# A change to a kernel

A Trainium2 kernel in raw Bass. Each change is traced through the code before it is run; then its result is given, and at the end why.

## The inputs

From the reference program:

~~~python
kernel_name = 'mk_perceiver_d2_seqx_r8_82b5a5'
~~~

The reference program's inputs, by name, type and shape:

~~~text
x: float32 [2, 128, 128]
ctx_1024: float32 [2, 2048, 128]
fside_BxSxS2_0: float32 [2, 128, 2048]
mask_1xSxS2_if1: int32 [1, 128, 2048]
mask_BxSxS2_ik1: int32 [2, 128, 2048]
L0_xattn_Wq: float32 [128, 128]
L0_xattn_bq: float32 [128]
L0_xattn_Wk: float32 [128, 128]
L0_xattn_bk: float32 [128]
L0_xattn_Wv: float32 [128, 128]
L0_xattn_bv: float32 [128]
L0_xattn_Wo: float32 [128, 128]
L0_xattn_bo: float32 [128]
L0_attn_W_write: float32 [128, 128]
L0_attn_W_read: float32 [128, 128]
L0_attn_decay: float32 []
L0_attn_log_alpha: float32 []
L0_ffn_w_gate: float32 [8, 128]
L0_ffn_w_fc: float32 [8, 64, 128]
L0_ffn_w_proj: float32 [8, 128, 64]
L1_xattn_wq_k: float32 [128, 128]
L1_xattn_wq_b: float32 [128]
L1_xattn_wk_k: float32 [128, 128]
L1_xattn_wk_b: float32 [128]
L1_xattn_wv_k: float32 [128, 128]
L1_xattn_wv_b: float32 [128]
L1_xattn_wo_k: float32 [128, 128]
L1_xattn_wo_b: float32 [128]
L1_attn_W_qkv: float32 [384, 128]
L1_attn_b_qkv: float32 [384]
L1_ffn_norm_g: float32 [128]
L1_ffn_norm_b: float32 [128]
L1_ffn_slot_g: float32 [128]
L1_ffn_slot_b: float32 [128]
L1_ffn_scale: float32 [1]
L1_ffn_slot_embeds: float32 [16, 64, 128]
L1_ffn_Wg: float32 [16, 128, 256]
L1_ffn_bg: float32 [16, 256]
L1_ffn_Wu: float32 [16, 128, 256]
L1_ffn_bu: float32 [16, 256]
L1_ffn_Wd: float32 [16, 256, 128]
L1_ffn_bd: float32 [16, 128]
~~~

## The kernel

This version passes the check below. Parts that the changes do not touch are left out, as marked.

~~~python
from contextlib import ExitStack
import concourse.bass as bass
from concourse import mybir
ALU = mybir.AluOpType
ACT = mybir.ActivationFunctionType
AX_X = mybir.AxisListType.X
F32 = mybir.dt.float32
BF16 = mybir.dt.bfloat16
I32 = mybir.dt.int32
B, N, D, T = 2, 128, 128, 2048
C = T // 128
HALF = T // 2
HEADS, DH = 16, 8
PARTS = 3
ROWS = PARTS * PARTS * DH
E0, I0 = 8, 64
E1, SLOTS, F1 = 16, 64, 256
# ... lines 18 to 22 left out
ITEMS = B * HEADS
# ... lines 24 to 30 stand in the diff
THIRD = (("wq1", 128), ("wo1", 128), ("wo1_b_rows", 128), ("wqkv_t", 384), ("bv_rows", 128), ("future", 128),
# ... lines 32 to 38 stand in the diff
mask1_ready s0_psum s0_masked s0_args s0_exp pt0_psum pt0_ready o0_psum o0_ready y0_psum x_ready
# ... lines 40 to 43 left out
scores_psum scores_masked exp_ready pt_psum pt_copied pg_dve pg_pool pv_psum heads_copied heads_psum
# ... lines 45 to 51 stand in the diff
    views, at = {}, 0
    for name, n in names:
        views[name] = packed[:, at:at + n]
        at += n
    return views
def build(nc, a, out, k_dram, q_dram):
    with ExitStack() as ctx:
        def sb(name, shape, dt=F32):
# ... lines 60 to 69 stand in the diff
        ctx_t = sb("ctx_t", [128, B, T])
# ... lines 71 to 73 left out
        k_parts = sb("k_parts", [128, PARTS, B, T], BF16)
        keys = sb("keys", [ROWS, RING, T], BF16)
        queries = sb("queries", [ROWS, HEADS, B * N], BF16)
        v = sb("v", [128, B, C, D])
        lg = sb("lg", [128, 2, T])
# ... lines 79 to 84 stand in the diff
        wg = ctx_t[:, :, :].rearrange("p b t -> p (b t)").rearrange("p (e f) -> p e f", e=E1)
# ... lines 86 to 91 left out
        xn = sb("xn", [128, B, D])
# ... lines 93 to 99 left out
        t0 = sb("t0", [128, B * N])
# ... lines 101 to 107 stand in the diff
        rowc = cols[:, 16:18]
        bqbk = cols[:, 18:19]
        alpha, lgam, e1col = cols[:, 19:20], cols[:, 20:21], cols[:, 21:22]
# ... lines 111 to 117 stand in the diff
        router = sb("router", [128, 8, B * E0])
        versus = sb("versus", [128, 3, B * E0 * E0])
        ps = ctx.enter_context(nc.psum_tensor("ps", [128, 8, 512], F32))
        def wide(slot):
            return ps[:, 2 * slot:2 * slot + 2, :].rearrange("p a n -> p (a n)")
        combine = lg[:, 0, :].rearrange("p (e b n) -> p e b n", e=E1, b=B)
        combine_t = lg[:, 1, :].rearrange("p (e n) -> p e n", e=E1)
        dispatch_t = pg[:, 0, :].rearrange("p (k n) -> p k n", k=16)
        dispatch = pg[:, 1, :].rearrange("p (b n) -> p b n", b=B)
        slots_t = mask1[:, 0, :].rearrange("p (e b n) -> p e b n", e=E1, b=B)
# ... lines 128 to 134 left out
        xt2 = xnt[:, :, 1:N + 1]
# ... lines 136 to 170 stand in the diff
            sp.dma_start(wu, a["wu"]).then_inc(s["wu_in"], 16)
            sp.dma_start(wd, a["wd"]).then_inc(s["wd_in"], 16)
            sp.dma_start(bd, a["bd"]).then_inc(s["bd_in"], 16)
            for i in range(RING, ITEMS):
                sp.wait_ge(s["scores_psum"], 2 * (i - RING) + 2)
                load_keys(i)
            sp.wait_ge(s["out_ready"], 2)
            sp.dma_start(out.rearrange("b n d -> n b d"), x[4]).then_inc(s["out_saved"], 16)
            sp.wait_ge(s["out_saved"], 16)
        @block.gpsimd
        def _(pool):
            chain = [0]
            def link(ins):
                chain[0] += 1
                ins.then_inc(s["pool_chain"], 1)
                pool.wait_ge(s["pool_chain"], chain[0])
            def inverse_root(k, n=B):
                pool.wait_ge(s["var_ready"], k + 1)
                pool.tensor_tensor(rstd[:, 0:n], ve[:, 0:n], minus_half[:, 0:n], ALU.pow).then_inc(s["rstd_ready"], 1)
# ... lines 190 to 193 left out
            def split(kb):
                b, half = kb // 2, kb % 2
                part = [k_parts[:, p, b, half * HALF:(half + 1) * HALF] for p in range(PARTS)]
                rest = k_full[:, kb % 2, :]
                pool.wait_ge(s["kp_copied"], kb + 1)
                link(pool.tensor_tensor(rest, rest, part[0], ALU.subtract))
# ... lines 200 to 215 stand in the diff
                    pool.wait_ge(s["pt_copied"], 2 * i + n + 1)
                    if n == 0 and i >= 2:
                        pool.wait_ge(s["pv_psum"], i - 1)
                    g = g_t[:, i // HEADS].rearrange("p c n -> p (c n)")[:, q * 512:(q + 1) * 512]
                    pool.tensor_tensor(pg[:, i % 2, q * 512:(q + 1) * 512], pc[:, n, :], g, ALU.mult)\
                        .then_inc(s["pg_pool"], 1)
# ... lines 222 to 224 left out
        def _(act):
            act.wait_ge(s["first_in"], 16)
            act.activation(e1col, w["decay"], ACT.Exp, scale=-1.0).then_inc(s["decay_exp"], 1)
            act.activation(alpha, w["log_alpha"], ACT.Exp).then_inc(s["decay_exp"], 1)
# ... lines 229 to 241 stand in the diff
                if kb >= 2:
                    act.wait_ge(s["k_parts"], kb - 1)
                act.activation(k_full[:, kb % 2, :], wide(kb % 2), ACT.Identity, bias=w["wk1_b"])
                act.activation(k_parts[:, 0, b, half * HALF:(half + 1) * HALF], wide(kb % 2), ACT.Identity,
                               bias=w["wk1_b"]).then_inc(s["kp_copied"], 1)
            act.wait_ge(s["logits_max"], 1)
            act.activation(router[:, 2, :], router[:, 1, :], ACT.Exp).then_inc(s["router_exp"], 1)
            act.wait_ge(s["h0_psum"], 1)
# ... lines 250 to 291 stand in the diff
                    act.wait_ge(s["hmid_ready"], 2 * (e - 1))
                for k in range(2):
                    act.activation(gate_h[:, e % 2, k, :], ps[:, 4 + e % 2, k * 128:(k + 1) * 128], ACT.Gelu,
                                   bias=w["bg"][:, 2 * e + k:2 * e + k + 1]).then_inc(s["gate_ready"], 1)
        @block.vector
        def _(dve):
            chain = [0]
            def link(ins):
                chain[0] += 1
                ins.then_inc(s["dve_chain"], 1)
                dve.wait_ge(s["dve_chain"], chain[0])
            norms = [0]
            def normalise(xin, xout, k, n=B):
                for b in range(n):
                    link(dve.bn_stats(stats[:, b, :], xin[:, b, :]))
                    link(dve.bn_aggr(mv[:, b, :], stats[:, b, :]))
                dve.tensor_scalar(ve[:, 0:n], mv[:, 0:n, 1:2].rearrange("p b o -> p (b o)"), EPS, None, ALU.add)\
                   .then_inc(s["var_ready"], 1)
                dve.wait_ge(s["rstd_ready"], k + 1)
                for b in range(n):
                    ins = dve.tensor_scalar(xout[:, b, :], xin[:, b, :], mv[:, b, 0:1], rstd[:, b:b + 1],
                                            ALU.subtract, ALU.mult)
                    if n == B:
                        ins.then_inc(s["xn_ready"], 1)
                    else:
                        ins.then_inc(s["se_ready"], 1)
# ... lines 318 to 327 stand in the diff
            keep_transpose(0)
            dve.wait_ge(s["decay_exp"], 1)
            dve.tensor_scalar(e1col, e1col, 1.0, None, ALU.add).then_inc(s["decay_one"], 1)
# ... lines 331 to 336 left out
            link(dve.tensor_tensor(xb[:, :, :], x[0], w["bo_rows"].unsqueeze(1).to_broadcast([128, B, D]), ALU.add))
# ... lines 338 to 355 left out
                dve.tensor_tensor(bias0[:, o], m0c[:, o], f, ALU.mult).then_inc(s["s0_args"], 1)
# ... lines 357 to 373 left out
            def keep_values(vb):
                b, half = vb // 2, vb % 2
                dve.wait_ge(s["vp_psum"], vb + 1)
                dve.tensor_tensor(v[:, b, half * 8:half * 8 + 8, :], wide(vb % 2).rearrange("p (c d) -> p c d", c=8),
                                  w["wv1_b_rows"].unsqueeze(1).to_broadcast([128, 8, D]), ALU.add)\
                   .then_inc(s["v_ready"], 1)
            dve.wait_ge(s["v0_psum"], 1)
            dve.tensor_copy(t0[:, :], ps[:, 7, 0:256]).then_inc(s["v0_ready"], 1)
# ... lines 382 to 403 stand in the diff
                return t.rearrange("p (b e) -> p b e", b=B)
# ... lines 405 to 409 left out
            dve.tensor_tensor(by_batch(shifted), by_batch(l), over_rest(top), ALU.subtract).then_inc(s["logits_max"], 1)
# ... lines 411 to 420 left out
            link(dve.scalar_tensor_tensor(out=wts, in0=rank, scalar=1.5, in1=ex, op0=ALU.is_lt, op1=ALU.mult))
# ... lines 422 to 438 stand in the diff
            link(dve.tensor_scalar(t0[:, :], ps[:, 5, 0:256], w["wq1_b"], -S1_SCALE, ALU.add, ALU.mult))
            link(dve.tensor_copy(q_split[:, 0, :], t0[:, :]))
# ... lines 441 to 446 stand in the diff
                   .then_inc(s["set_ready"], 1)
# ... lines 448 to 460 stand in the diff
            def by_group(i, n):
                q = 2 * n
                dve.wait_ge(s["pt_psum"], 4 * i + q + 1)
                if n == 0 and i >= 2:
                    dve.wait_ge(s["pv_psum"], i - 1)
# ... lines 466 to 482 stand in the diff
            dve.wait_ge(s["wo_psum"], 1)
# ... lines 484 to 488 left out
            dve.tensor_scalar(t0[:, :], ps[:, 7, 0:256], w["bq_self"], -S0_SCALE, ALU.add, ALU.mult).then_inc(s["q2_ready"], 1)
            dve.wait_ge(s["v2_psum"], 1)
            dve.tensor_tensor(t2[:, :].rearrange("p (b n) -> p b n", b=B), ps[:, 3, 0:256].rearrange("p (b n) -> p b n", b=B),
                              w["bv_rows"].unsqueeze(1).to_broadcast([128, B, D]), ALU.add).then_inc(s["v2_ready"], 1)
            dve.wait_ge(s["cs_psum"], 1)
            for b in range(B):
                dve.tensor_tensor_reduce(lg[:, 0, b * N:(b + 1) * N], ps[:, 4, b * N:(b + 1) * N], w["future"], 1.0, FAR,
                                         ALU.add, ALU.min, m2[:, b:b + 1]).then_inc(s["cs_masked"], 1)
# ... lines 497 to 505 left out
            dve.tensor_scalar(t0[:, :], ps[:, 6, 0:256], w["norm_g"], w["norm_b"], ALU.mult, ALU.add).then_inc(s["xft_ready"], 1)
# ... lines 507 to 532 stand in the diff
                    dve.wait_ge(s["y_psum"], e - 1)
                dve.tensor_tensor(eo[:, e % 2, :], ps[:, 2 + e % 2, 0:128], bd[:, e, :], ALU.add).then_inc(s["eo_ready"], 1)
            dve.wait_ge(s["bd_in"], 16)
# ... lines 536 to 552 left out
        def _(pe):
            mm, tp = pe.matmul, pe.transpose
# ... lines 555 to 585 left out
            def project_keys(kb):
                b, half = kb // 2, kb % 2
                if kb < 2:
                    pe.wait_ge(s["s0_masked"], 3 + kb)
                else:
                    pe.wait_ge(s["kp_copied"], kb - 1)
                for n in range(2):
                    ins = mm(ps[:, 2 * half + n, :], w["wk1"],
                             ctx_t[:, b, half * HALF + n * 512:half * HALF + (n + 1) * 512], start=True, stop=True)
                ins.then_inc(s["kp_psum"], 1)
            def project_values(vb):
                b, half = vb // 2, vb % 2
                if vb < 2:
                    pe.wait_ge(s["kp_copied"], 3 + vb)
                else:
                    pe.wait_ge(s["v_ready"], vb - 1)
                for c in range(8):
                    t = (half * 8 + c) * 128
                    ins = mm(ps[:, 2 * half + c // 4, (c % 4) * 128:(c % 4 + 1) * 128], ctx_t[:, b, t:t + 128], w["wv1"],
                             start=True, stop=True)
# ... lines 606 to 612 stand in the diff
                for q in range(4):
# ... lines 614 to 616 left out
                    for n in range(4):
# ... lines 618 to 625 stand in the diff
                    ins = mm(ps[:, 6, b * N:(b + 1) * N], ctx_r[:, b, c, :], pg[:, b, c * 128:(c + 1) * 128],
                             start=(c == 0), stop=(c == C - 1))
                ins.then_inc(s["o0_psum"], 1)
# ... lines 629 to 635 stand in the diff
                ins = mm(ps[:, 7, b * N:(b + 1) * N], xt(b), w["ww_t"], start=True, stop=True)
            ins.then_inc(s["v0_psum"], 1)
# ... lines 638 to 655 stand in the diff
                ins = mm(ps[:, 7, b * E0:(b + 1) * E0], xt(b), w["wgate_t"], start=True, stop=True)
            ins.then_inc(s["rl_psum"], 1)
# ... lines 658 to 664 stand in the diff
                    at = b * 512 + k * 128
# ... lines 666 to 673 left out
            transpose_rows(3, 6)
# ... lines 675 to 689 stand in the diff
                    at = half * HALF + n * 512
                    ins = mm(ps[:, 2 * half + n, :], queries[:, h, b * N:(b + 1) * N], keys[:, i % RING, at:at + 512],
# ... lines 692 to 747 stand in the diff
            ins.then_inc(s["att_psum"], 1)
# ... lines 749 to 754 left out
            mm(ps[:, 7, 0:256], w["wqkv_t"][:, 0:128], xt2, start=True, stop=True).then_inc(s["q2_psum"], 1)
            mm(ps[:, 5, 0:256], w["wqkv_t"][:, 128:256], xt2, start=True, stop=True).then_inc(s["k2_psum"], 1)
# ... lines 757 to 774 left out
            pe.wait_ge(s["xft_ready"], 1)
# ... lines 776 to 802 stand in the diff
                    pe.wait_ge(s["gate_ready"], 2 * (e - 1))
# ... lines 804 to 838 left out
def kernel(**inputs):
# ... lines 840 to 843 left out
    def rows(vector):
# ... lines 845 to 850 stand in the diff
    select = np.zeros((128, 4, DH), f)
# ... lines 852 to 855 left out
    qkv_b = i["L1_attn_b_qkv"]
    parts = {
# ... lines 858 to 865 left out
# ... lines 866 to 882 stand in the diff
# ... lines 883 to 892 left out
    for name, array in arrays.items():
# ... lines 894 to 900 stand in the diff
    return r.results[0]["out_0"]
~~~

## The check

Each version is built for the chip and then run in the instruction-level simulator with its race detector on. The run must end, and the outputs must be finite and agree with the reference within bounds. A version can fail by a data race, a semaphore race, a deadlock, NaN or inf, wrong values, a read of memory that it has not written, or a refusal by the build. The simulator fills memory that was never written with NaN and refuses most reads of bytes that still belong to an earlier tile.

## Change 1, to the kernel above

~~~diff
--- before.py
+++ after.py
@@ -24,7 +24,8 @@
 RING = 4
 S0_SCALE = float(D) ** -0.5
 S1_SCALE = float(DH) ** -0.5
-FIRST = (("ident", 128), ("x", B * D), ("wq_t", 128), ("wk_t", 128), ("wv_t", 128), ("wo", 128), ("bo_rows", 128),
+START = (("ident", 128), ("x", B * D))
+FIRST = (("wq_t", 128), ("wk_t", 128), ("wv_t", 128), ("wo", 128), ("bo_rows", 128),
          ("bq", 1), ("bk", 1), ("bv", 1), ("decay", 1), ("log_alpha", 1), ("wk1_b", 1))
 SECOND = (("wk1", 128), ("wv1", 128), ("wv1_b_rows", 128), ("steps", 128), ("causal", 128), ("ww_t", 128), ("wr_t", 128),
           ("wgate_t", E0), ("lower", E0 * E0), ("wfc_t", E0 * I0), ("wproj_t", E0 * I0))
@@ -32,7 +33,7 @@
          ("select", 4 * DH), ("norm_g_rows", 128), ("norm_b_rows", 128), ("bg", 2 * E1), ("bu", 2 * E1),
          ("wq1_b", 1), ("bq_self", 1), ("bk_self", 1), ("norm_g", 1), ("norm_b", 1), ("slot_g", 1), ("slot_b", 1), ("scale", 1))
 SIGNALS = """
-first_in second_in third_in ctxt_in0 ctxt_in1 ctxr_in mask0_in mask1_in g_in slots_in wg_in wu_in wd_in bd_in
+start_in first_in second_in third_in ctxt_in0 ctxt_in1 ctxr_in mask0_in mask1_in g_in slots_in wg_in wu_in wd_in bd_in
 ones_set dve_chain pool_chain
 var_ready rstd_ready xn_ready xnt_psum xnt_ready
 fold_src fold_psum fold_ready qp_psum qp_ready row_psum xb_ready
@@ -45,7 +46,7 @@
 at_ready att_psum att_ready wo_psum
 q2_psum k2_psum v2_psum q2_ready k2_ready v2_ready cs_psum cs_masked cs_exp pst_psum pst_ready ys_psum
 se_rstd se_ready se_psum set_ready xf_ready xft_ready
-ln_psum ln_max combine_exp ls_psum ls_shift dispatch_exp dispatch_ready dt_psum dt_dve dt_act ct_psum ct_dve ct_act
+ln_psum ln_max combine_exp ls_psum ls_max dispatch_exp dispatch_ready dt_psum dt_dve ct_psum ct_dve ct_act
 sl_psum sl_dve sl_act g_psum u_psum gate_ready hmid_ready eo_psum eo_ready y_psum out_ready out_saved
 """.split()
 def columns(packed, names):
@@ -60,10 +61,11 @@
             return ctx.enter_context(nc.sbuf_tensor(name, shape, dt))
         s = {name: ctx.enter_context(nc.semaphore(name)) for name in SIGNALS}
         keys_in = [s[f"keys_in{i}"] for i in range(RING)]
+        start = sb("start", [128, sum(n for _, n in START)])
         first = sb("first", [128, sum(n for _, n in FIRST)])
-        second = sb("second", [128, sum(n for _, n in SECOND)])
+        second = sb("second", [128, T])
         third = sb("third", [128, sum(n for _, n in THIRD)])
-        w = {**columns(first, FIRST), **columns(second, SECOND), **columns(third, THIRD)}
+        w = {**columns(start, START), **columns(first, FIRST), **columns(second, SECOND), **columns(third, THIRD)}
         ident = w["ident"]
         ones = sb("ones", [128, 128])
         minus_half = sb("minus_half", [128, 8])
@@ -79,6 +81,7 @@
         pg = sb("pg", [128, 2, T])
         pc = sb("pc", [128, 2, 512])
         se_t = sb("se_t", [128, NS])
+        ring = [lg[:, 0, :], lg[:, 1, :], second[:, :]]
         mask0 = g_t[:, 1].rearrange("p c n -> p (c n)")
         k_full = g_t[:, 0].rearrange("p (u c) n -> p u (c n)", u=2)
         se = pc[:, :, :].rearrange("p a (k d) -> p (a k) d", d=D)
@@ -101,7 +104,7 @@
         t1 = sb("t1", [128, B * N])
         t2 = sb("t2", [128, B * N])
         q_split = sb("q_split", [128, PARTS, B * N], BF16)
-        heads_sb = sb("heads_sb", [128, 512])
+        heads_sb = sb("heads_sb", [128, 256])
         cols = sb("cols", [128, 96])
         m0 = cols[:, 0:4]
         flag, nflag, bias0, m0c, den0, rinv0 = (cols[:, 4 + 2 * i:6 + 2 * i] for i in range(6))
@@ -111,7 +114,7 @@
         m2, den2, rinv2 = cols[:, 22:24], cols[:, 24:26], cols[:, 26:28]
         m_c, den_c, rinv_c = cols[:, 28:30], cols[:, 30:32], cols[:, 32:34]
         sg, sbias = cols[:, 34:35], cols[:, 35:36]
-        mn = cols[:, 36:40]
+        mn = cols[:, 72:78]
         d_max, d_sum = cols[:, 40:56], cols[:, 56:72]
         den1 = sb("den1", [128, ITEMS])
         rinv1 = sb("rinv1", [128, ITEMS])
@@ -136,35 +139,36 @@
         block = ctx.enter_context(nc.Block())
         @block.sync
         def _(sp):
+            sp.dma_start(start[:, :], a["start"]).then_inc(s["start_in"], 16)
             sp.dma_start(first[:, :], a["first"]).then_inc(s["first_in"], 16)
             sp.dma_start(ctx_t[:, 0, :], a["ctx_t"][:, 0, :]).then_inc(s["ctxt_in0"], 16)
             sp.dma_start(mask0.bitcast(I32), a["mask0"]).then_inc(s["mask0_in"], 16)
             sp.dma_start(ctx_t[:, 1, :], a["ctx_t"][:, 1, :]).then_inc(s["ctxt_in1"], 16)
-            sp.dma_start(second[:, :], a["second"]).then_inc(s["second_in"], 16)
+            sp.dma_start(second[:, 0:sum(n for _, n in SECOND)], a["second"]).then_inc(s["second_in"], 16)
             sp.dma_start(ctx_r[:, :, :, :], a["ctx_r"]).then_inc(s["ctxr_in"], 16)
             sp.dma_start(se, a["slots"]).then_inc(s["slots_in"], 16)
             sp.dma_start(third[:, :], a["third"]).then_inc(s["third_in"], 16)
             sp.dma_start(mask1[:, :, :].bitcast(I32), a["mask1"]).then_inc(s["mask1_in"], 16)
             for b in range(B):
                 sp.wait_ge(s["k_parts"], 2 * b + 2)
-                sp.dma_start(k_dram[b].rearrange("a r t -> r a t"), k_parts[:, :, b, :]).then_inc(s["k_saved"], 16)
+                for p in range(PARTS):
+                    sp.dma_start(k_dram[b, :, p], k_parts[:, p, b, :]).then_inc(s["k_saved"], 16)
             sp.wait_ge(s["s0_masked"], 4)
             sp.dma_start(g_t[:, :, :, :], a["g_t"]).then_inc(s["g_in"], 16)
             def load_keys(i):
                 b, h = i // HEADS, i % HEADS
-                for r in range(PARTS):
-                    sp.dma_start(keys[24 * r:24 * r + 24, i % RING, :], k_dram[b, :, DH * h:DH * h + DH, :])\
-                      .then_inc(keys_in[i % RING], 16)
-            sp.wait_ge(s["k_saved"], 32)
+                sp.dma_start(keys[:, i % RING, :], k_dram[b, h].rearrange("p d t -> (p d) t").unsqueeze(0)
+                             .to_broadcast([PARTS, PARTS * DH, T])).then_inc(keys_in[i % RING], 16)
+            sp.wait_ge(s["k_saved"], 16 * B * PARTS)
             for i in range(RING):
                 load_keys(i)
             sp.wait_ge(s["q_parts"], 1)
-            sp.dma_start(q_dram.rearrange("a r n -> r a n"), q_split[:, :, :]).then_inc(s["q_saved"], 16)
+            sp.dma_start(q_dram.rearrange("r p n -> p r n"), q_split[:, :, :]).then_inc(s["q_saved"], 16)
             sp.wait_ge(s["q_saved"], 16)
             for r in range(PARTS):
-                for p in range(PARTS):
-                    sp.dma_start(queries[24 * r + 8 * p:24 * r + 8 * p + 8, :, :],
-                                 q_dram[r].rearrange("(h d) n -> d h n", d=DH)).then_inc(s["queries_in"], 16)
+                sp.dma_start(queries[24 * r:24 * r + 24, :, :],
+                             q_dram[r].rearrange("(d h) n -> d (h n)", d=DH).unsqueeze(0)
+                             .to_broadcast([PARTS, DH, HEADS * B * N])).then_inc(s["queries_in"], 16)
             sp.wait_ge(s["vp_psum"], 4)
             sp.dma_start(wg, a["wg"]).then_inc(s["wg_in"], 16)
             sp.wait_ge(s["o0_psum"], 2)
@@ -200,16 +204,16 @@
                 link(pool.tensor_scalar(part[1], rest, 1.0, 0.0, ALU.mult, ALU.add))
                 pool.tensor_tensor(part[2], rest, part[1], ALU.subtract).then_inc(s["k_parts"], 1)
             split(0)
+            inverse_root(1)
             split(1)
-            inverse_root(1)
+            inverse_root(2)
             split(2)
-            inverse_root(2, 8)
-            split(3)
-            inverse_root(3)
-            inverse_root(4)
             pool.wait_ge(s["mask1_in"], 16)
             pool.tensor_scalar(mask1[:, :, :], mask1[:, :, :].bitcast(I32), -MASKED, MASKED, ALU.mult, ALU.add)\
                 .then_inc(s["mask1_ready"], 1)
+            inverse_root(3)
+            split(3)
+            inverse_root(4, 8)
             pool.wait_ge(s["g_in"], 16)
             for i in range(ITEMS):
                 for n, q in enumerate((1, 3)):
@@ -229,13 +233,13 @@
             act.wait_ge(s["decay_one"], 1)
             act.activation(lgam, e1col, ACT.Ln).then_inc(s["decay_log"], 1)
             act.wait_ge(s["decay_log"], 1)
+            for b in range(B):
+                act.wait_ge(s["s0_args"], b + 1)
+                act.activation(lg[:, b, :], lg[:, b, :], ACT.Exp, bias=bias0[:, b:b + 1], scale=nflag[:, b:b + 1],
+                               accum_out=den0[:, b:b + 1]).then_inc(s["s0_exp"], 1)
             act.wait_ge(s["second_in"], 16)
             act.wait_ge(s["decay_one"], 2)
             act.activation(w["steps"], w["steps"], ACT.Exp, scale=lgam).then_inc(s["decay_log"], 1)
-            for b in range(B):
-                act.wait_ge(s["s0_args"], b + 1)
-                act.activation(lg[:, b, :], lg[:, b, :], ACT.Exp, bias=bias0[:, b:b + 1], scale=nflag[:, b:b + 1],
-                               accum_out=den0[:, b:b + 1]).then_inc(s["s0_exp"], 1)
             for kb in range(4):
                 b, half = kb // 2, kb % 2
                 act.wait_ge(s["kp_psum"], kb + 1)
@@ -250,42 +254,48 @@
             act.activation(hid, ps[:, 4:6, :].rearrange("p a n -> p (a n)"), ACT.Gelu).then_inc(s["gelu0_ready"], 1)
             def exponentials(i):
                 act.wait_ge(s["scores_masked"], 2 * i + 2)
-                act.activation(lg[:, i % 2, :], lg[:, i % 2, :], ACT.Exp, bias=mn[:, 2 * (i % 2) + 1:2 * (i % 2) + 2],
+                act.activation(ring[i % 3], ring[i % 3], ACT.Exp, bias=mn[:, 2 * (i % 3) + 1:2 * (i % 3) + 2],
                                scale=-1.0, accum_out=den1[:, i:i + 1]).then_inc(s["exp_ready"], 1)
+            def copy_quarter(i, n):
+                act.wait_ge(s["pt_psum"], 4 * i + 2 * n + 2)
+                if i > 0:
+                    act.wait_ge(s["pg_pool"], 2 * (i - 1) + n + 1)
+                act.activation(pc[:, n, :], ps[:, 7 if n else 5, :], ACT.Copy).then_inc(s["pt_copied"], 1)
+            def copy_heads(g):
+                act.wait_ge(s["pv_psum"], 2 * g + 2)
+                if g:
+                    act.wait_ge(s["heads_psum"], g)
+                act.activation(heads_sb[:, :], ps[:, 6, 0:256], ACT.Copy).then_inc(s["heads_copied"], 1)
             exponentials(0)
             for i in range(ITEMS):
-                for n in range(2):
-                    act.wait_ge(s["pt_psum"], 4 * i + 2 * n + 2)
-                    if i > 0:
-                        act.wait_ge(s["pg_pool"], 2 * (i - 1) + n + 1)
-                    act.activation(pc[:, n, :], ps[:, 5, :], ACT.Copy).then_inc(s["pt_copied"], 1)
                 if i + 1 < ITEMS:
                     exponentials(i + 1)
-                if i % 4 == 0 and i:
-                    act.wait_ge(s["pv_psum"], i)
-                    act.activation(heads_sb[:, :], ps[:, 6, :], ACT.Copy).then_inc(s["heads_copied"], 1)
-            act.wait_ge(s["pv_psum"], ITEMS)
-            act.wait_ge(s["heads_psum"], ITEMS // 4 - 1)
-            act.activation(heads_sb[:, :], ps[:, 6, :], ACT.Copy).then_inc(s["heads_copied"], 1)
+                copy_quarter(i, 0)
+                if i % 2 and i >= 3:
+                    copy_heads((i - 3) // 2)
+                copy_quarter(i, 1)
+            copy_heads(ITEMS // 2 - 1)
             act.wait_ge(s["k2_psum"], 1)
             act.activation(t1[:, :], ps[:, 5, 0:256], ACT.Identity, bias=w["bk_self"]).then_inc(s["k2_ready"], 1)
             for b in range(B):
                 act.wait_ge(s["cs_masked"], b + 1)
                 act.activation(lg[:, 0, b * N:(b + 1) * N], lg[:, 0, b * N:(b + 1) * N], ACT.Exp, bias=m2[:, b:b + 1],
                                scale=-1.0, accum_out=den2[:, b:b + 1]).then_inc(s["cs_exp"], 1)
+            for g in range(4):
+                act.wait_ge(s["ls_max"], g + 1)
+                for t in range(4 * g, 4 * g + 4):
+                    ins = act.activation(dispatch_t[:, t, :], ps[:, 4 + g, (t % 4) * N:(t % 4 + 1) * N], ACT.Exp,
+                                         bias=d_max[:, t:t + 1], accum_out=d_sum[:, t:t + 1])
+                ins.then_inc(s["dispatch_exp"], 1)
             for b in range(B):
                 act.wait_ge(s["ln_max"], b + 1)
-                act.activation(combine[:, :, b, :], wide(b).rearrange("p (e n) -> p e n", e=E1), ACT.Exp, bias=m_c[:, b:b + 1],
-                               accum_out=den_c[:, b:b + 1]).then_inc(s["combine_exp"], 1)
-            act.wait_ge(s["ls_shift"], 1)
-            act.activation(pg[:, 0, :], pg[:, 0, :], ACT.Exp).then_inc(s["dispatch_exp"], 1)
-            act.wait_ge(s["ct_psum"], 1)
-            act.activation(lg[:, 1, 1024:2048], wide(3), ACT.Copy).then_inc(s["ct_act"], 1)
-            act.wait_ge(s["dt_psum"], 1)
-            act.activation(dispatch[:, 1, :], wide(1), ACT.Copy).then_inc(s["dt_act"], 1)
+                act.activation(combine[:, :, b, :], wide(b).rearrange("p (e n) -> p e n", e=E1), ACT.Exp,
+                               bias=m_c[:, b:b + 1], accum_out=den_c[:, b:b + 1]).then_inc(s["combine_exp"], 1)
             act.wait_ge(s["sl_psum"], 2)
             act.activation(slots_t[:, :, 1, :], wide(1).rearrange("p (e n) -> p e n", e=E1), ACT.Copy)\
                .then_inc(s["sl_act"], 1)
+            act.wait_ge(s["ct_psum"], 2)
+            act.activation(lg[:, 1, 1024:2048], wide(3), ACT.Copy).then_inc(s["ct_act"], 1)
             for e in range(E1):
                 act.wait_ge(s["g_psum"], e + 1)
                 if e >= 2:
@@ -318,10 +328,11 @@
             def keep_transpose(k):
                 dve.wait_ge(s["xnt_psum"], k + 1)
                 dve.tensor_copy(xt2, ps[:, 6, 0:256].rearrange("p (b n) -> p b n", b=B)).then_inc(s["xnt_ready"], 1)
+            dve.wait_ge(s["start_in"], 16)
+            normalise(x[0], xn, 0)
             dve.wait_ge(s["first_in"], 16)
             dve.tensor_tensor(t2[:, 0:1], w["bq"], w["bk"], ALU.mult).then_inc(s["fold_src"], 1)
             dve.tensor_scalar(wob[:, :], w["wo"], w["bv"], None, ALU.mult).then_inc(s["fold_src"], 1)
-            normalise(x[0], xn, 0)
             dve.wait_ge(s["fold_psum"], 1)
             dve.tensor_copy(folds[:, 0:387], ps[:, 7, 0:387]).then_inc(s["fold_ready"], 1)
             dve.wait_ge(s["ones_set"], 2)
@@ -382,22 +393,15 @@
             dve.wait_ge(s["st_psum"], 1)
             dve.tensor_tensor(t1[:, :].rearrange("p (b n) -> p b n", b=B), ps[:, 4, 0:256].rearrange("p (b n) -> p b n", b=B),
                               w["steps"].unsqueeze(1).to_broadcast([128, B, N]), ALU.mult).then_inc(s["sm_ready"], 1)
-            keep_values(0)
             dve.wait_ge(s["rd_psum"], 1)
             dve.tensor_copy(t2[:, :], ps[:, 5, 0:256]).then_inc(s["rd_ready"], 1)
-            keep_values(1)
             dve.wait_ge(s["ro_psum"], 1)
             link(dve.scalar_tensor_tensor(out=xb[:, :, :].rearrange("p b d -> p (b d)"), in0=ps[:, 6, 0:256], scalar=alpha,
                                           in1=xn[:, :, :].rearrange("p b d -> p (b d)"), op0=ALU.mult, op1=ALU.add))
             link(dve.tensor_tensor(x[2][:, :, :], x[1][:, :, :], xb[:, :, :], ALU.add))
-            dve.wait_ge(s["slots_in"], 16)
-            dve.wait_ge(s["third_in"], 16)
-            normalise(se, se, 2, 8)
-            link(dve.tensor_tensor(sg, w["slot_g"], w["scale"], ALU.mult))
-            link(dve.tensor_tensor(sbias, w["slot_b"], w["scale"], ALU.mult))
-            normalise(x[2], xn, 3)
+            normalise(x[2], xn, 2)
             keep_transpose(2)
-            keep_values(2)
+            keep_values(0)
             l, shifted, ex, rank, wts, gates = (router[:, i, :] for i in (0, 1, 2, 3, 4, 5))
             pair, top = router[:, 6, 0:B], router[:, 7, 0:B]
             def by_batch(t):
@@ -422,17 +426,19 @@
             link(dve.tensor_reduce(pair, by_batch(wts), AX_X, ALU.add))
             link(dve.reciprocal(pair, pair))
             link(dve.tensor_tensor(by_batch(gates), by_batch(wts), over_rest(pair), ALU.mult))
+            keep_values(1)
             dve.wait_ge(s["gelu0_ready"], 1)
             dve.tensor_tensor(hid.rearrange("p (g i) -> p g i", i=I0), hid.rearrange("p (g i) -> p g i", i=I0),
                               gates.unsqueeze(2).to_broadcast([128, B * E0, I0]), ALU.mult).then_inc(s["hw_ready"], 1)
-            keep_values(3)
+            keep_values(2)
             for b in range(B):
                 dve.wait_ge(s["ht_psum"], b + 1)
                 dve.tensor_copy(lg[:, 1, b * 512:(b + 1) * 512], ps[:, 6 + b, :]).then_inc(s["ht_ready"], 1)
             dve.wait_ge(s["f0_psum"], 1)
             link(dve.tensor_tensor(x[3][:, :, :].rearrange("p b d -> p (b d)"), ps[:, 4, 0:256],
                                    x[2][:, :, :].rearrange("p b d -> p (b d)"), ALU.add))
-            normalise(x[3], xn, 4)
+            dve.wait_ge(s["third_in"], 16)
+            normalise(x[3], xn, 3)
             keep_transpose(3)
             link(dve.tensor_tensor(xb[:, :, :], x[3][:, :, :], w["wo1_b_rows"].unsqueeze(1).to_broadcast([128, B, D]), ALU.add))
             dve.wait_ge(s["q1_psum"], 1)
@@ -441,6 +447,11 @@
             link(dve.tensor_tensor(t0[:, :], t0[:, :], q_split[:, 0, :], ALU.subtract))
             link(dve.tensor_copy(q_split[:, 1, :], t0[:, :]))
             dve.tensor_tensor(q_split[:, 2, :], t0[:, :], q_split[:, 1, :], ALU.subtract).then_inc(s["q_parts"], 1)
+            keep_values(3)
+            dve.wait_ge(s["slots_in"], 16)
+            normalise(se, se, 4, 8)
+            link(dve.tensor_tensor(sg, w["slot_g"], w["scale"], ALU.mult))
+            link(dve.tensor_tensor(sbias, w["slot_b"], w["scale"], ALU.mult))
             for n in range(2):
                 dve.wait_ge(s["se_psum"], n + 1)
                 dve.tensor_scalar(se_t[:, n * 512:(n + 1) * 512], ps[:, 6 + n, :], sg, sbias, ALU.mult, ALU.add)\
@@ -448,13 +459,13 @@
             dve.wait_ge(s["mask1_ready"], 1)
             dve.wait_ge(s["g_in"], 16)
             def mask_scores(i, half):
-                b, slot = i // HEADS, 2 * (i % 2) + half
+                b, slot = i // HEADS, 2 * (i % 3) + half
                 dve.wait_ge(s["scores_psum"], 2 * i + half + 1)
-                if half == 0 and i >= 2:
-                    dve.wait_ge(s["pt_psum"], 4 * (i - 1))
+                if half == 0 and i >= 3:
+                    dve.wait_ge(s["pt_psum"], 4 * (i - 2))
                 if half:
                     dve.wait_ge(s["scores_masked"], 2 * i + 1)
-                dve.tensor_tensor_reduce(lg[:, i % 2, half * HALF:(half + 1) * HALF], wide(half),
+                dve.tensor_tensor_reduce(ring[i % 3][:, half * HALF:(half + 1) * HALF], wide(half),
                                          mask1[:, b, half * HALF:(half + 1) * HALF], 1.0,
                                          mn[:, slot - 1:slot] if half else FAR, ALU.add, ALU.min, mn[:, slot:slot + 1])\
                    .then_inc(s["scores_masked"], 1)
@@ -466,17 +477,18 @@
                 g = g_t[:, i // HEADS].rearrange("p c n -> p (c n)")[:, q * 512:(q + 1) * 512]
                 dve.tensor_tensor(pg[:, i % 2, q * 512:(q + 1) * 512], ps[:, 4, :], g, ALU.mult)\
                    .then_inc(s["pg_dve"], 1)
-            mask_scores(0, 0)
-            mask_scores(0, 1)
+            for i in range(2):
+                mask_scores(i, 0)
+                mask_scores(i, 1)
             for i in range(ITEMS):
                 for n in range(2):
-                    if i + 1 < ITEMS:
-                        mask_scores(i + 1, n)
+                    if i + 2 < ITEMS:
+                        mask_scores(i + 2, n)
                     by_group(i, n)
             dve.wait_ge(s["exp_ready"], ITEMS)
             link(dve.reciprocal(rinv1[:, :], den1[:, :]))
-            dve.wait_ge(s["heads_psum"], ITEMS // 4)
-            dve.tensor_tensor(t0[:, :].rearrange("p (i d) -> p i d", d=DH), ps[:, 7, 0:256].rearrange("p (i d) -> p i d", d=DH),
+            dve.wait_ge(s["heads_psum"], ITEMS // 2)
+            dve.tensor_tensor(t0[:, :].rearrange("p (i d) -> p i d", d=DH), ps[:, 6, 256:512].rearrange("p (i d) -> p i d", d=DH),
                               rinv1[:, :].unsqueeze(2).to_broadcast([128, ITEMS, DH]), ALU.mult).then_inc(s["at_ready"], 1)
             dve.wait_ge(s["att_psum"], 1)
             dve.tensor_copy(t1[:, :], ps[:, 4, 0:256]).then_inc(s["att_ready"], 1)
@@ -507,26 +519,32 @@
             link(dve.tensor_tensor(xb[:, :, :], xn[:, :, :], w["norm_g_rows"].unsqueeze(1).to_broadcast([128, B, D]), ALU.mult))
             dve.tensor_tensor(xb[:, :, :], xb[:, :, :], w["norm_b_rows"].unsqueeze(1).to_broadcast([128, B, D]), ALU.add)\
                .then_inc(s["xf_ready"], 1)
-            dve.wait_ge(s["ls_psum"], 1)
-            lsp = ps[:, 4:8, :].rearrange("p a (k n) -> p (a k) n", n=N)
-            link(dve.tensor_reduce(d_max, lsp, AX_X, ALU.max))
-            dve.tensor_tensor(dispatch_t, lsp, d_max.unsqueeze(2).to_broadcast([128, 16, N]), ALU.subtract)\
-               .then_inc(s["ls_shift"], 1)
+            for g in range(4):
+                dve.wait_ge(s["ls_psum"], g + 1)
+                dve.tensor_reduce(d_max[:, 4 * g:4 * g + 4], ps[:, 4 + g, :].rearrange("p (t n) -> p t n", n=N), AX_X, ALU.max,
+                                  negate=True).then_inc(s["ls_max"], 1)
             for b in range(B):
                 dve.wait_ge(s["ln_psum"], b + 1)
                 dve.tensor_reduce(m_c[:, b:b + 1], wide(b), AX_X, ALU.max, negate=True).then_inc(s["ln_max"], 1)
-            dve.wait_ge(s["dispatch_exp"], 1)
-            link(dve.tensor_reduce(d_sum, dispatch_t, AX_X, ALU.add))
-            link(dve.reciprocal(d_sum, d_sum))
-            dve.tensor_tensor(dispatch_t, dispatch_t, d_sum.unsqueeze(2).to_broadcast([128, 16, N]), ALU.mult)\
-               .then_inc(s["dispatch_ready"], 1)
+            def keep_dispatch(g):
+                dve.wait_ge(s["dt_psum"], g + 1)
+                dve.tensor_copy(dispatch.rearrange("p b (k n) -> p k b n", n=128)[:, 2 * g:2 * g + 2],
+                                ps[:, 4 + g, :].rearrange("p (k b n) -> p k b n", k=2, b=B)).then_inc(s["dt_dve"], 1)
+            for g in range(4):
+                dve.wait_ge(s["dispatch_exp"], g + 1)
+                group = slice(4 * g, 4 * g + 4)
+                link(dve.reciprocal(d_sum[:, group], d_sum[:, group]))
+                dve.tensor_tensor(dispatch_t[:, group, :], dispatch_t[:, group, :],
+                                  d_sum[:, group].unsqueeze(2).to_broadcast([128, 4, N]), ALU.mult)\
+                   .then_inc(s["dispatch_ready"], 1)
+                if g:
+                    keep_dispatch(g - 1)
+            keep_dispatch(3)
+            dve.wait_ge(s["sl_psum"], 1)
+            dve.tensor_copy(slots_t[:, :, 0, :], wide(0).rearrange("p (e n) -> p e n", e=E1)).then_inc(s["sl_dve"], 1)
             dve.wait_ge(s["ct_psum"], 1)
             dve.tensor_copy(lg[:, 1, 0:1024], wide(2)).then_inc(s["ct_dve"], 1)
-            dve.wait_ge(s["dt_psum"], 1)
-            dve.tensor_copy(dispatch[:, 0, :], wide(0)).then_inc(s["dt_dve"], 1)
             link(dve.reciprocal(rinv_c, den_c))
-            dve.wait_ge(s["sl_psum"], 1)
-            dve.tensor_copy(slots_t[:, :, 0, :], wide(0).rearrange("p (e n) -> p e n", e=E1)).then_inc(s["sl_dve"], 1)
             def add_down_bias(e):
                 dve.wait_ge(s["eo_psum"], e + 1)
                 if e >= 2:
@@ -606,7 +624,6 @@
                 ins.then_inc(s["vp_psum"], 1)
             pe.wait_ge(s["second_in"], 16)
             project_keys(0)
-            project_keys(1)
             pe.wait_ge(s["ctxr_in"], 16)
             for b in range(B):
                 pe.wait_ge(s["s0_exp"], b + 1)
@@ -618,8 +635,6 @@
                         c = 4 * q + n
                         ins = tp(ps[:, 4 + t % 2, n * 128:(n + 1) * 128], lg[:, b, c * 128:(c + 1) * 128], ident)
                     ins.then_inc(s["pt0_psum"], 1)
-                if b == 0:
-                    project_keys(2)
                 for c in range(C):
                     if c % 4 == 0:
                         pe.wait_ge(s["pt0_ready"], 4 * b + c // 4 + 1)
@@ -629,7 +644,7 @@
                 pe.wait_ge(s["o0_ready"], b + 1)
                 mm(ps[:, 7, b * N:(b + 1) * N], t1[:, b * N:(b + 1) * N], folds[:, 128:256], start=True, stop=True)\
                     .then_inc(s["y0_psum"], 1)
-            project_keys(3)
+            project_keys(1)
             transpose_rows(1, 2)
             pe.wait_ge(s["xnt_ready"], 2)
             for b in range(B):
@@ -638,18 +653,18 @@
             for b in range(B):
                 ins = mm(ps[:, 4, b * N:(b + 1) * N], xnt[:, b, 0:N], xt(b), start=True, stop=True)
             ins.then_inc(s["st_psum"], 1)
-            project_values(0)
+            project_keys(2)
             pe.wait_ge(s["v0_ready"], 1)
             pe.wait_ge(s["sm_ready"], 1)
             for b in range(B):
                 ins = mm(ps[:, 5, b * N:(b + 1) * N], t0[:, b * N:(b + 1) * N], t1[:, b * N:(b + 1) * N], start=True, stop=True)
             ins.then_inc(s["rd_psum"], 1)
-            project_values(1)
             pe.wait_ge(s["rd_ready"], 1)
             for b in range(B):
                 ins = mm(ps[:, 6, b * N:(b + 1) * N], t2[:, b * N:(b + 1) * N], w["wr_t"], start=True, stop=True)
             ins.then_inc(s["ro_psum"], 1)
-            project_values(2)
+            project_keys(3)
+            project_values(0)
             transpose_rows(2, 4)
             pe.wait_ge(s["xnt_ready"], 3)
             for b in range(B):
@@ -658,7 +673,8 @@
             for b in range(B):
                 ins = mm(ps[:, 4 + b, :], xt(b), w["wfc_t"], start=True, stop=True)
             ins.then_inc(s["h0_psum"], 1)
-            project_values(3)
+            project_values(1)
+            project_values(2)
             pe.wait_ge(s["hw_ready"], 1)
             for b in range(B):
                 for k in range(4):
@@ -675,15 +691,11 @@
             pe.wait_ge(s["xnt_ready"], 4)
             pe.wait_ge(s["third_in"], 16)
             mm(ps[:, 5, 0:256], w["wq1"], xt2, start=True, stop=True).then_inc(s["q1_psum"], 1)
-            pe.wait_ge(s["se_ready"], 8)
-            for n in range(2):
-                for k in range(4):
-                    ins = tp(ps[:, 6 + n, k * 128:(k + 1) * 128], se[:, 4 * n + k, :], ident)
-                ins.then_inc(s["se_psum"], 1)
+            project_values(3)
             def scores(i, half):
                 b, h = i // HEADS, i % HEADS
                 if half == 0:
-                    pe.wait_ge(keys_in[i % RING], 48 * (i // RING + 1))
+                    pe.wait_ge(keys_in[i % RING], 16 * (i // RING + 1))
                 if i >= 1:
                     pe.wait_ge(s["scores_masked"], 2 * i + half - 1)
                 for n in range(2):
@@ -692,56 +704,64 @@
                              start=True, stop=True)
                 ins.then_inc(s["scores_psum"], 1)
             def transpose_quarter(i, q):
+                bank = (4, 5, 4, 7)[q]
                 if q == 0:
                     pe.wait_ge(s["exp_ready"], i + 1)
-                t = 2 * i + q // 2
-                if t >= 1:
-                    pe.wait_ge(s["pt_copied" if q % 2 else "pg_dve"], t)
+                if bank == 4 and (i or q):
+                    pe.wait_ge(s["pg_dve"], 2 * i + q // 2)
+                elif bank != 4 and i:
+                    pe.wait_ge(s["pt_copied"], 2 * (i - 1) + q // 2 + 1)
                 for n in range(4):
                     c = 4 * q + n
-                    ins = tp(ps[:, 4 + q % 2, n * 128:(n + 1) * 128], lg[:, i % 2, c * 128:(c + 1) * 128], ident)
+                    ins = tp(ps[:, bank, n * 128:(n + 1) * 128], ring[i % 3][:, c * 128:(c + 1) * 128], ident)
                 ins.then_inc(s["pt_psum"], 1)
             def weigh_values(i):
                 b, h = i // HEADS, i % HEADS
-                if i % 4 == 0 and i:
-                    pe.wait_ge(s["heads_copied"], i // 4)
+                if i % 2 == 0 and i:
+                    pe.wait_ge(s["heads_copied"], i // 2)
                 for q in range(4):
                     pe.wait_ge(s["pg_pool" if q % 2 else "pg_dve"], 2 * i + q // 2 + 1)
                     for j in range(4):
                         c = 4 * q + j
-                        ins = mm(ps[32 * j:32 * j + 32, 6, (h % 4) * 128:(h % 4 + 1) * 128],
+                        ins = mm(ps[32 * j:32 * j + 32, 6, (h % 2) * 128:(h % 2 + 1) * 128],
                                  v[:, b, c, 32 * (h // 4):32 * (h // 4) + 32], pg[:, i % 2, c * 128:(c + 1) * 128],
                                  start=(q == 0), stop=(q == 3))
                 ins.then_inc(s["pv_psum"], 1)
             def gather_heads(g):
                 pe.wait_ge(s["heads_copied"], g + 1)
-                for n in range(4):
-                    i = 4 * g + n
-                    ins = mm(ps[:, 7, i * DH:(i + 1) * DH], heads_sb[:, n * 128:(n + 1) * 128],
-                             w["select"][:, n * DH:(n + 1) * DH], start=True, stop=True)
+                for n in range(2):
+                    i = 2 * g + n
+                    ins = mm(ps[:, 6, 256 + i * DH:256 + (i + 1) * DH], heads_sb[:, n * 128:(n + 1) * 128],
+                             w["select"][:, (i % 4) * DH:(i % 4 + 1) * DH], start=True, stop=True)
                 ins.then_inc(s["heads_psum"], 1)
-            pe.wait_ge(s["queries_in"], 16 * 9)
+            pe.wait_ge(s["queries_in"], 16 * PARTS)
+            for i in range(2):
+                scores(i, 0)
+                scores(i, 1)
+            pe.wait_ge(s["se_ready"], 8)
+            for n in range(2):
+                for k in range(4):
+                    ins = tp(ps[:, 6 + n, k * 128:(k + 1) * 128], se[:, 4 * n + k, :], ident)
+                ins.then_inc(s["se_psum"], 1)
+            scores(2, 0)
+            scores(2, 1)
             pe.wait_ge(s["v_ready"], 4)
             pe.wait_ge(s["set_ready"], 2)
-            scores(0, 0)
-            scores(0, 1)
-            scores(1, 0)
-            scores(1, 1)
             for i in range(ITEMS):
                 transpose_quarter(i, 0)
                 transpose_quarter(i, 1)
-                if i + 2 < ITEMS:
-                    scores(i + 2, 0)
+                if i + 3 < ITEMS:
+                    scores(i + 3, 0)
                 transpose_quarter(i, 2)
                 transpose_quarter(i, 3)
-                if i + 2 < ITEMS:
-                    scores(i + 2, 1)
+                if i + 3 < ITEMS:
+                    scores(i + 3, 1)
                 if i >= 1:
                     weigh_values(i - 1)
-                if i % 4 == 1 and i > 4:
-                    gather_heads(i // 4 - 1)
+                if i % 2 and i >= 3:
+                    gather_heads((i - 3) // 2)
             weigh_values(ITEMS - 1)
-            gather_heads(ITEMS // 4 - 1)
+            gather_heads(ITEMS // 2 - 1)
             pe.wait_ge(s["at_ready"], 1)
             for b in range(B):
                 ins = tp(ps[:, 4, b * N:(b + 1) * N], t0[:, b * N:(b + 1) * N], ident)
@@ -776,27 +796,28 @@
             for k in range(8):
                 ins = mm(ps[:, 4 + k // 2, (k % 2) * 256:(k % 2 + 1) * 256], se_t[:, k * 128:(k + 1) * 128], t0[:, :],
                          start=True, stop=True)
-            ins.then_inc(s["ls_psum"], 1)
+                if k % 2:
+                    ins.then_inc(s["ls_psum"], 1)
             for b in range(B):
                 for n in range(2):
                     ins = mm(ps[:, 2 * b + n, :], t0[:, b * N:(b + 1) * N], se_t[:, n * 512:(n + 1) * 512], start=True, stop=True)
                 ins.then_inc(s["ln_psum"], 1)
+            for g in range(4):
+                pe.wait_ge(s["dispatch_ready"], g + 1)
+                for t in range(4):
+                    ins = tp(ps[:, 4 + g, t * 128:(t + 1) * 128], dispatch_t[:, 4 * g + t, :], ident)
+                ins.then_inc(s["dt_psum"], 1)
+            pe.wait_ge(s["xf_ready"], 1)
             pe.wait_ge(s["combine_exp"], 2)
-            pe.wait_ge(s["ls_shift"], 1)
-            for e in range(E1):
-                ins = tp(ps[:, 4 + e // 4, (e % 4) * 128:(e % 4 + 1) * 128], combine[:, e, :, :].rearrange("p b n -> p (b n)"), ident)
-            ins.then_inc(s["ct_psum"], 1)
-            pe.wait_ge(s["dispatch_ready"], 1)
-            for k in range(8):
-                for b in range(B):
-                    ins = tp(ps[:, 2 * b + k // 4, (k % 4) * 128:(k % 4 + 1) * 128], dispatch_t[:, 2 * k + b, :], ident)
-            ins.then_inc(s["dt_psum"], 1)
-            pe.wait_ge(s["xf_ready"], 1)
-            for b in range(B):
-                pe.wait_ge(s["dt_act" if b else "dt_dve"], 1)
+            pe.wait_ge(s["dt_dve"], 4)
+            for b in range(B):
                 for n in range(2):
                     ins = mm(ps[:, 2 * b + n, :], xb[:, b, :], dispatch[:, b, n * 512:(n + 1) * 512], start=True, stop=True)
                 ins.then_inc(s["sl_psum"], 1)
+            for e in range(E1):
+                ins = tp(ps[:, 4 + e // 4, (e % 4) * 128:(e % 4 + 1) * 128], combine[:, e, :, :].rearrange("p b n -> p (b n)"), ident)
+                if e % 8 == 7:
+                    ins.then_inc(s["ct_psum"], 1)
             def up(e):
                 rhs = slots_t[:, e, :, :]
                 if e >= 2:
@@ -845,6 +866,8 @@
         return np.broadcast_to(vector.reshape(1, -1), (128, vector.size))
     def col(vector):
         return vector.reshape(128, 1)
+    def by_width(matrix):
+        return matrix.reshape(-1, HEADS, DH).transpose(0, 2, 1).reshape(-1, 128)
     f = np.float32
     j, p = np.arange(N)[:, None], np.arange(N)[None, :]
     e, o = np.arange(E0)[:, None], np.arange(E0)[None, :]
@@ -866,17 +889,18 @@
         "wgate_t": i["L0_ffn_w_gate"].T, "lower": rows((o < e).astype(f).reshape(-1)),
         "wfc_t": i["L0_ffn_w_fc"].reshape(E0 * I0, D).T,
         "wproj_t": i["L0_ffn_w_proj"].transpose(0, 2, 1).reshape(4, 128, D).transpose(1, 0, 2).reshape(128, 4 * D),
-        "wq1": i["L1_xattn_wq_k"], "wo1": i["L1_xattn_wo_k"], "wo1_b_rows": rows(i["L1_xattn_wo_b"]),
+        "wq1": by_width(i["L1_xattn_wq_k"]), "wo1": i["L1_xattn_wo_k"], "wo1_b_rows": rows(i["L1_xattn_wo_b"]),
         "wqkv_t": i["L1_attn_W_qkv"].T, "bv_rows": rows(qkv_b[256:384]),
         "future": np.where(p > j, f(CAUSAL), f(0)).astype(f), "select": select.reshape(128, 4 * DH),
         "norm_g_rows": rows(i["L1_ffn_norm_g"]), "norm_b_rows": rows(i["L1_ffn_norm_b"]),
         "bg": i["L1_ffn_bg"].reshape(2 * E1, 128).T, "bu": i["L1_ffn_bu"].reshape(2 * E1, 128).T,
-        "wq1_b": col(i["L1_xattn_wq_b"]), "bq_self": col(qkv_b[0:128]), "bk_self": col(qkv_b[128:256]),
+        "wq1_b": col(by_width(i["L1_xattn_wq_b"][None])[0]), "bq_self": col(qkv_b[0:128]), "bk_self": col(qkv_b[128:256]),
         "norm_g": col(i["L1_ffn_norm_g"]), "norm_b": col(i["L1_ffn_norm_b"]), "slot_g": col(i["L1_ffn_slot_g"]),
         "slot_b": col(i["L1_ffn_slot_b"]), "scale": rows(i["L1_ffn_scale"]),
     }
     c = i["ctx_1024"]
     arrays = {
+        "start": np.concatenate([parts[n] for n, _ in START], axis=1),
         "first": np.concatenate([parts[n] for n, _ in FIRST], axis=1),
         "second": np.concatenate([parts[n] for n, _ in SECOND], axis=1),
         "third": np.concatenate([parts[n] for n, _ in THIRD], axis=1),
@@ -894,7 +918,7 @@
         feeds[f"in_{name}"] = array = np.ascontiguousarray(array)
         aps[name] = nc.dram_tensor(f"in_{name}", array.shape, mybir.dt.from_np(array.dtype), kind="ExternalInput").ap()
     out = nc.dram_tensor("out_0", (B, N, D), F32, kind="ExternalOutput").ap()
-    k_dram = nc.dram_tensor("k_dram", (B, PARTS, 128, T), BF16, kind="Internal").ap()
+    k_dram = nc.dram_tensor("k_dram", (B, HEADS, PARTS, DH, T), BF16, kind="Internal").ap()
     q_dram = nc.dram_tensor("q_dram", (PARTS, 128, B * N), BF16, kind="Internal").ap()
     build(nc, aps, out, k_dram, q_dram)
     r = run(nc, [feeds], core_ids=[0])
~~~

### Trace

1. The diff, hunk by hunk.
- `START` splits `ident` and `x` off `first`; `start_in` is new; `ls_shift` becomes `ls_max`; `dt_act` goes.
- `second` is widened to T; `ring` gives three score buffers, the third being `second`; `heads_sb` is 256 wide; `mn` is `cols[:, 72:78]`.
- SP: `k_dram` and `q_dram` are re-laid, and `keys`/`queries` are loaded by broadcast DMAs.
- Pool: splits and inverse roots are reordered.
- ACT: `s0_exp` is earlier, exponentials use `ring[i % 3]`, quarter 3 uses bank 7, heads are copied in pairs, and dispatch exponentials run in four groups.
- DVE: `keep_values` and `normalise(se, ...)` are moved, scores are masked two items ahead, and the dispatch code is split.
- PE: key and value projections are moved; the `se` transposes move behind `scores(0)` and `scores(1)`; score look-ahead is three; heads go to bank 6 columns 256:512.
- Host: `by_width` permutes the query columns and bias.

2. Space and columns. `SECOND` holds 7·128 + 8 + 64 + 512 + 512 = 1992 floats. Widening it to 2048 adds 224 bytes, and `heads_sb` gives back 1024. `start` plus `first` equals the old `first`. The printed `cols` users end at 72 and `mn` takes 72 to 77 of 96. No overlap.

3. DMA shapes and counts. `keys[:, slot, :]` has 72·2048 elements, and the source has 3·24·2048. The old load already paired `[24, T]` with `[3, 8, T]`, so equal element counts with different ranks can be accepted. There is one DMA per item, and PE waits for `16 * (i // RING + 1)`: item 0 needs 16, item 4 needs 32, item 31 needs 128. `k_saved` is 16·2·3 = 96, matching six DMAs. `queries_in` waits 48 for three DMAs. The destination partitions come from dim 0 alone.

4. Head layout. `by_width` puts new column 16·d + h at old column 8·h + d. `q_dram[r].rearrange("(d h) n -> d (h n)")` reads rows 16·d + h, which agrees. K rows stay 8·h + d, written linearly through `[HEADS, DH]`. Within a group, keys vary part then d, and queries repeat part r over three groups. All nine part products appear. Values are consistent.

5. Does Pool's new order block? Root 1 needs `normalise(x[1])`, whose producers follow only `project_keys(0)`. `split(1)` needs `kp_copied` 2, from `project_keys(1)` after the layer-0 attention. `split(2)` needs 3, after `st_psum`. Root 3 needs `f0_psum`. The route there uses `project_values(1)`, which needs `kp_copied` 4, and ACT's fourth copy needs `k_parts` 2. Splits 0 and 1 supply that, so root 3 standing before `split(3)` does not block.

6. Is `second` free when it becomes ring buffer 2? Its last printed readers are `project_values(3)` through `wv1` and `keep_values(3)` through `wv1_b_rows`. DVE performs `keep_values(3)` after `vp_psum` 4, and `mask_scores(2, 0)` stands later on that queue, behind the `dve_chain` waits of `normalise(se, se, 4, 8)`. For reuse, item 3 waits `pt_psum` 4·(3−2) = 4, item 16 waits 56, and item 31 waits 116. Each is the count when the buffer's previous item has been transposed. This closes.

7. Banks 2 and 3 at the first scores. `project_values(3)` fills `wide(1)`, and `keep_values(3)` reads it. DVE now reads it after the increment of `q_parts`. PE reaches `scores(0, 1)`, which writes banks 2 and 3, after `pe.wait_ge(s["queries_in"], 16 * PARTS)`. The chain behind it runs SP, `q_saved`, `q_parts`. For i = 0 there is no `scores_masked` wait, and `pe.wait_ge(s["v_ready"], 4)` has moved behind `scores(2, 1)`. Nothing orders the read before the write. Two DMA round trips make a real overlap unlikely, but the missing edge is a possible race. Banks 0 and 1 are covered, because `keep_values(2)` precedes `q_parts`.

8. Can the moved `se` transposes be reached? PE queue, in order:
- `scores(0, 0)`, `scores(0, 1)`: no `scores_masked` wait at i = 0.
- `scores(1, 0)`: `pe.wait_ge(s["scores_masked"], 2 * i + half - 1)` asks for 1.
- `scores(1, 1)`: asks for 2.
- wait `se_ready` 8, then eight transposes raising `se_psum` to 1 and 2.

DVE queue, in order:
- `q_parts`, `keep_values(3)`, `normalise(se, se, 4, 8)`, `sg`, `sbias`.
- `dve.wait_ge(s["se_psum"], n + 1)` for n = 0, asking for 1.
- `se_t` writes, `mask1_ready`, `g_in`.
- only then `mask_scores(0, 0)`, whose `.then_inc(s["scores_masked"], 1)` is the first increment.

The question is whether another increment of `scores_masked` comes sooner. The printed code has only the one inside `mask_scores`, first called after those waits. The sole printed increment of `se_psum` is in the PE block after `scores(1, 1)`. PE at `scores(1, 0)` holds at `scores_masked` 0, while DVE holds at `se_psum` 0. Each increment stands behind the other's wait.

9. Could DVE stop before that point and change the picture? `keep_values(3)` needs `vp_psum` 4, which PE supplies before `queries_in`. The `se` normalisation needs `slots_in` and Pool's root 4, which follows `split(3)`. Neither depends on `scores(1)`. So DVE arrives at `se_psum`, and the cycle closes on every schedule. In the old order the `se` transposes preceded all scores, so no cycle existed.

10. Remaining places, briefly. In the main loop quarter 3 goes to bank 7; its `pt_copied` wait 2·(i−1) + 2 covers the earlier copy. Heads copies and gathers both number 16, matching `ITEMS // 2`. At the tail, `ls_psum`, `ls_max` and `dispatch_exp` each reach 4, and `dt_dve` reaches 4. PE cannot get to these lines.

11. Weighing. The missing edge on banks 2 and 3 is a possible race, with the DVE read well ahead in time. The circle between `scores_masked` 1 and `se_psum` 1 holds on every schedule and ends all progress before any output is stored. The likelier first report is therefore a hang, with the race as the alternative if the detector speaks as `scores(0, 1)` runs.

Verdict before the run: it deadlocks (chance of passing: 2 in 100).

### Result

The version failed with a data race.

~~~text
PsumBankConflict: PSUM bank conflict (core 0): PE WRITE(ps) and the earlier DVE READ(ps) both use PSUM bank 2, partitions 0-31, and nothing orders them: the earlier instruction is DVE instruction #109 and engine PE is only synchronized with DVE instructions through #108.
Prior Instruction I-999 : DVE TensorTensor wait:S[vp_psum]>=4 out=[dt.float32@v_set+3072:[[4096, 128], [1, 1024]]] in=[dt.float32@ps_set+1024:[[4096, 128], [1, 1024]], dt.float32@second_set+256:[[2048, 128], [0, 8], [1, 128]]] op=AluOpType.add  update:S[v_ready]++1
Current Instruction I-1865 :  PE Matmult out=[dt.float32@ps_set+1024:[[4096, 128], [1, 512]]] in=[dt.bfloat16@keys_set+1024:[[8192, 72], [1, 512]], dt.bfloat16@queries_set:[[4096, 72], [1, 128]]] start_tensor_calc=True stop_tensor_calc=True tile_size=(128, 128) tile_position=(0, 0) 
~~~

## Trying a fix

Step 7: DVE #109 is `keep_values(3)`, reading bank 2 after `vp_psum` 4; the PE write at `ps_set+1024` is `scores(0, 1)`. PE needs `v_ready` 4 first. Step 8's cycle is broken by masking items 0 and 1 first. Early `sl` signals likely expose the `ct` reads too.

~~~diff
--- before.py
+++ after.py
@@ -453,8 +453,4 @@
             link(dve.tensor_tensor(sg, w["slot_g"], w["scale"], ALU.mult))
             link(dve.tensor_tensor(sbias, w["slot_b"], w["scale"], ALU.mult))
-            for n in range(2):
-                dve.wait_ge(s["se_psum"], n + 1)
-                dve.tensor_scalar(se_t[:, n * 512:(n + 1) * 512], ps[:, 6 + n, :], sg, sbias, ALU.mult, ALU.add)\
-                   .then_inc(s["set_ready"], 1)
             dve.wait_ge(s["mask1_ready"], 1)
             dve.wait_ge(s["g_in"], 16)
@@ -481,4 +477,8 @@
                 mask_scores(i, 0)
                 mask_scores(i, 1)
+            for n in range(2):
+                dve.wait_ge(s["se_psum"], n + 1)
+                dve.tensor_scalar(se_t[:, n * 512:(n + 1) * 512], ps[:, 6 + n, :], sg, sbias, ALU.mult, ALU.add)\
+                   .then_inc(s["set_ready"], 1)
             for i in range(ITEMS):
                 for n in range(2):
@@ -736,4 +736,5 @@
                 ins.then_inc(s["heads_psum"], 1)
             pe.wait_ge(s["queries_in"], 16 * PARTS)
+            pe.wait_ge(s["v_ready"], 4)
             for i in range(2):
                 scores(i, 0)
@@ -746,5 +747,4 @@
             scores(2, 0)
             scores(2, 1)
-            pe.wait_ge(s["v_ready"], 4)
             pe.wait_ge(s["set_ready"], 2)
             for i in range(ITEMS):
@@ -819,4 +819,6 @@
                 if e % 8 == 7:
                     ins.then_inc(s["ct_psum"], 1)
+            pe.wait_ge(s["ct_dve"], 1)
+            pe.wait_ge(s["ct_act"], 1)
             def up(e):
                 rhs = slots_t[:, e, :, :]
~~~

Behind the `queries_in` wait, `v_ready` 4 depends only on `vp_psum` 4, so PE can wait before `scores(0, 0)`. DVE then supplies `scores_masked` 1 to 4, PE reaches the `se` transposes, and `set_ready` 2 still guards banks 6 and 7. Both `ct` signals come after PE work already queued, so waiting for them closes no cycle. The main risk is another hidden missing edge in the unprinted tail; the printed counts and bank reuse close. Chance of passing: 80 in 100.

The patched version passed the check.

The run confirms that the patched version has no reported race and gets past the old cycle; it was not run on a chip. The patch cures both faults and keeps scores 0 and 1 ahead of the `se` transposes. It orders more than needed: `scores(0, 0)` writes banks 0 and 1, yet waits for `v_ready` 4. The `ct_dve` and `ct_act` waits guess at left-out lines, and no run tested them alone.

## Why change 1 failed

The deciding rule comes from the message: a conflict is an unordered pair, whatever the timing. Before the change, `v_ready` 4 was awaited ahead of `scores(0, 0)`, and `keep_values(3)` stood ahead of the increment of `q_parts`, on which `queries_in` depends; either orders the read.

The second fault's rule: two queues that each wait for an increment queued behind the other's wait cannot proceed. The old order had the `se` transposes ahead of all scores.

By the Trainium skill's PSUM page, an overlap on one bank and quadrant raises an error and can give wrong data. Two DMA trips make overlap on a chip unlikely (not run). The cycle would hang a chip on every schedule (not run).

The trace in hindsight. Step 7 found the exact pair and then set it aside with "Two DMA round trips make a real overlap unlikely, but the missing edge is a possible race". The check asks whether anything orders the two accesses, not whether they come close in time. Nothing did, so the fault was as certain as the hang.

Step 11 then ranked by force instead of by position. `scores(0, 1)` needs only `queries_in` and, through `scores(0, 0)`, the first count of `keys_in[0]`; neither waits for `keep_values(3)`. The cycle first holds PE at `scores(1, 0)`, where `2 * i + half - 1` is 1. In the printed loop `for i in range(2)`, `scores(0, 1)` stands directly before `scores(1, 0)`, so PE issues the racing write before it can block. That order was on the page.

Steps 8 and 9 recount correctly. That hang is real in the code but was not run, since the race stopped the simulation. The patched version lacks it, because DVE masks items 0 and 1 before it waits for `se_psum`.

To carry over. When a reader of a PSUM bank is moved behind the increment that releases the bank's next writer, and the wait on that reader's own semaphore is moved later, check the first unguarded write. Where a race and a deadlock share a queue, and the race's other access stands ahead of the other queue's blocked wait, rank them by which instruction the shared queue issues first.
